# A change to a kernel

A Trainium2 kernel in Tile for eight cores. Each change is traced through the code before it is run; then its result is given, and at the end why.

## The inputs

From the reference program:

~~~python
kernel_name = 'mk_conv_seq_d2_conv_nchw256_cc1be4'
~~~

The reference program's inputs, by name, type and shape, before any split over the cores:

~~~text
x: bfloat16 [32, 256, 32, 32]
L0_conv_Wg: bfloat16 [128, 256]
L0_conv_bg: bfloat16 [128]
L0_conv_Wth: bfloat16 [128, 256]
L0_conv_bth: bfloat16 [128]
L0_conv_Wph: bfloat16 [128, 256]
L0_conv_bph: bfloat16 [128]
L0_conv_Ww: bfloat16 [256, 128]
L0_conv_bw: bfloat16 [256]
L0_conv_gamma: bfloat16 [256]
L0_conv_beta: bfloat16 [256]
L1_conv_weights: bfloat16 [256, 256, 3, 3]
L1_conv_gamma: bfloat16 [256]
L1_conv_beta: bfloat16 [256]
~~~

## The kernel

This version passes the check below.

~~~python
import math
import ml_dtypes
import numpy as np
from concourse import bass, mybir
from concourse.libnrt import (
    PhysicalAddress,
    get_dma_mask_from_physical,
    logical_to_physical_core_id,
)
BF16 = mybir.dt.bfloat16
F16 = mybir.dt.float16
F32 = mybir.dt.float32
AF = mybir.ActivationFunctionType
ALU = mybir.AluOpType
ET = mybir.EngineType
AX = mybir.AxisListType
GROUPS = [list(range(8))]
J = 4
HW = 1024
PW = 34
EPS = 1e-5
G = 4
NPIX = 32 * HW
O_X = 0
O_U = 16384
O_YP = 28672
O_ZZ = 36864
O_REC = 53248
O_P = 36864
O_TH = 69632
O_PH = 73728
O_G = 77824
O_YN = 84064
O_SGN = 90112
O_HS = 99328
O_UP = 108544
O_RAW = 117760
O_A = 127232
O_WY = 136576
O_V = 153664
O_YC = 153664
O_ZERO = 157760
def input_shard_spec():
    return {"x": (("core_a", "core_b", "hbm"), None, None, None)}
def kernel(tc, ins, outs):
    nc = tc.nc
    out = outs[0]
    x_in = ins["x"]
    eye = np.eye(128, dtype=np.float32)
    identb_d = nc.inline_tensor(eye.astype(ml_dtypes.bfloat16), name="c_identb")
    with (
        tc.sbuf_pool(name="misc", bufs=1) as misc,
        tc.sbuf_pool(name="main", bufs=1) as main,
    ):
        xall = main.tile([128, J, 2, HW], BF16, name="x", offset=O_X)
        xt = [xall[:, j] for j in range(J)]
        wsm = misc.tile([128, 3, 256], BF16, name="wsm")
        ww = misc.tile([128, 2, 128], BF16, name="ww")
        identb = misc.tile([128, 128], BF16, name="identb")
        identh = misc.tile([128, 128], F16, name="identh")
        vecb = misc.tile([128, 16], BF16, name="vecb")
        vec = misc.tile([128, 16], F32, name="vec")
        raw = [main.tile([128, 2304], BF16, name=f"raw{h}", offset=O_RAW + h * 4608) for h in range(2)]
        def xview(j):
            return x_in[j].rearrange("(k p) h w -> p k (h w)", p=128)
        nc.gpsimd.dma_start(out=identb[:], in_=identb_d[:, :])
        nc.sync.dma_start(out=wsm[:, 1, :], in_=ins["L0_conv_Wph"][:, :])
        nc.scalar.dma_start(out=wsm[:, 0, :], in_=ins["L0_conv_Wth"][:, :])
        nc.sync.dma_start(out=xt[0][:, 0, :], in_=xview(0)[:, 0, :])
        nc.scalar.dma_start(out=xt[0][:, 1, :], in_=xview(0)[:, 1, :])
        nc.sync.dma_start(out=wsm[:, 2, :], in_=ins["L0_conv_Wg"][:, :])
        with nc.allow_non_contiguous_dma("small vectors"):
            nc.gpsimd.dma_start(out=vecb[:, 0:1], in_=ins["L0_conv_bth"].rearrange("(p o) -> p o", o=1))
        nc.scalar.dma_start(out=ww[:], in_=ins["L0_conv_Ww"].rearrange("(k p) c -> p k c", p=128))
        nc.sync.dma_start(out=xt[1], in_=xview(1))
        wv = ins["L1_conv_weights"].rearrange("(k p) i a b -> k p (i a b)", p=128)
        for h in range(2):
            nc.sync.dma_start(out=raw[h][:], in_=wv[h])
        nc.sync.dma_start(out=xt[2], in_=xview(2))
        nc.sync.dma_start(out=xt[3], in_=xview(3))
        with nc.allow_non_contiguous_dma("small vectors"):
            for c, n in ((4, "L0_conv_gamma"), (6, "L0_conv_beta")):
                nc.sync.dma_start(out=vecb[:, c : c + 2], in_=ins[n].rearrange("(k p) -> p k", p=128))
            for c, n in ((8, "L1_conv_gamma"), (12, "L1_conv_beta")):
                for half in range(2):
                    nc.sync.dma_start(
                        out=vecb[half * 64 : half * 64 + 64, c : c + 4], in_=ins[n].rearrange("(g p) -> p g", p=64)
                    )
        nc.vector.tensor_copy(identh[:], identb[:])
        mhalf = misc.tile([128, 2], F32, name="mhalf")
        nc.gpsimd.memset(mhalf[:], -0.5)
        st1 = misc.tile([128, 2, 9, 6], F32, name="st1")
        mv1 = misc.tile([128, 2, 2, 2], F32, name="mv1")
        sq1 = misc.tile([128, 2, 2], F32, name="sq1")
        rcv1 = misc.tile([128, 8, 8], F32, name="rcv1")
        gl1 = misc.tile([128, 2, 2], F32, name="gl1")
        s1 = misc.tile([128, 2], F32, name="s1")
        t1 = misc.tile([128, 2], F32, name="t1")
        tmp1 = misc.tile([128, 2], F32, name="tmp1")
        nm1 = misc.tile([128, 2], F32, name="nm1")
        asum = misc.tile([128, 2], F32, name="asum")
        asp = misc.tile([128, 2, 2], F32, name="asp")
        asg = misc.tile([128, 4], F32, name="asg")
        en = misc.tile([128, 4], F32, name="en")
        acc2 = misc.tile([128, G, 2, 15], F32, name="acc2")
        acc = acc2[:, :, 0]
        nc.gpsimd.memset(acc2[:], 0.0)
        rsall = misc.tile([128, J, 8, 1], F32, name="rsall")
        inr = misc.tile([128, J * 8], F32, name="inr")
        inrb = misc.tile([128, J * 8], BF16, name="inrb")
        ones = misc.tile([128, 1], BF16, name="ones")
        flag = misc.tile([1, 1], F32, name="flag")
        nc.gpsimd.memset(ones[:], 1.0)
        diag = misc.tile([128, 2, 128], F16, name="diag")
        W1 = misc.tile([128, 3, 2, 64], BF16, name="W1")
        wT = misc.tile([128, 6, 128], BF16, name="wT")
        wwT = misc.tile([128, 2, 128], BF16, name="wwT")
        wyall = main.tile([128, J, 2, HW], F16, name="wy", offset=O_WY)
        wy = [wyall[:, j] for j in range(J)]
        U = main.tile([128, 12, 2, 256], BF16, name="U", offset=O_U)
        sgn = [main.tile([128, 9, 256], BF16, name=f"sgn{h}", offset=O_SGN + h * 4608) for h in range(2)]
        up = [main.tile([128, 2, 3, 256], BF16, name=f"up{h}", offset=O_UP + h * 3072) for h in range(2)]
        e02 = main.tile([128, 2, 3, 256], BF16, name="e02", offset=O_UP + 6144)
        def sign_weights(h, part):
            isl = slice(part * 128, part * 128 + 128)
            nc.scalar.activation(
                sgn[h][:, :, isl].rearrange("p t i -> p i t"),
                raw[h][:].rearrange("p (i t) -> p i t", t=9)[:, isl], AF.Sign,
            )
        def abs_weights(h, part):
            nc.vector.tensor_reduce(
                asp[:, h, part : part + 1], raw[h][:, part * 1152 : part * 1152 + 1152], AX.X, ALU.add,
                apply_absolute_value=True,
            )
            if part == 1:
                nc.vector.tensor_tensor(asum[:, h : h + 1], asp[:, h, 0:1], asp[:, h, 1:2], ALU.add)
        def prep_weights(h):
            nc.gpsimd.tensor_tensor(e02[:, h], sgn[h][:, 0:3], sgn[h][:, 6:9], ALU.add)
            nc.gpsimd.tensor_tensor(up[h][:, 0], e02[:, h], sgn[h][:, 3:6], ALU.add)
            nc.gpsimd.tensor_tensor(up[h][:, 1], e02[:, h], sgn[h][:, 3:6], ALU.subtract)
        def utrans(h, parts):
            for kk in parts:
                src = up[h][:, kk - 1] if kk in (1, 2) else sgn[h][:, kk * 2 : kk * 2 + 3, :]
                nc.sync.dma_start_transpose(
                    out=U[:, kk * 3 : kk * 3 + 3].rearrange("p e k o -> p (e k) o")[:, :, h * 128 : h * 128 + 128],
                    in_=src.rearrange("p e i -> p (e i)"),
                )
        def w1trans():
            nc.sync.dma_start_transpose(
                out=W1[:].rearrange("p e k o -> p (e k) o"),
                in_=sgn[0][0:64, 3:6, :].rearrange("p e i -> p (e i)"),
            )
        with tc.psum_pool(name="psA", bufs=1) as psA:
            def mm(dtype=F32, n=512):
                return psA.tile([128, n], dtype, name="mm", tag="mm", bufs=4)
            zero = main.tile([128, 512], BF16, name="zero", offset=O_ZERO)
            nc.vector.memset(zero[:], 0.0)
            def warm(n):
                ps = mm()
                for _ in range(n):
                    nc.tensor.matmul(ps[:], zero[:, :128], zero[:], start=True, stop=True)
            th, ph, gT, P, yn = {}, {}, {}, {}, {}
            def wtrans(i):
                pw = mm(BF16, 1024)
                for k in range(2):
                    nc.tensor.transpose(pw[:, k * 128 : (k + 1) * 128], wsm[:, i, k * 128 : (k + 1) * 128], identb[:])
                nc.vector.tensor_copy(wT[:, i * 2 : i * 2 + 2, :].rearrange("p a b -> p (a b)"), pw[:, :256])
            def wwtrans():
                pw = mm(BF16, 1024)
                for k in range(2):
                    nc.tensor.transpose(pw[:, k * 128 : (k + 1) * 128], ww[:, k, :], identb[:])
                nc.vector.tensor_copy(wwT[:].rearrange("p a b -> p (a b)"), pw[:, :256])
            pending = []
            def later(evacuate, wait=True):
                if wait:
                    pending.append(evacuate)
                else:
                    evacuate()
            def project(j, wi, n):
                d = ph if wi else th
                if n == 0:
                    o = (O_PH if wi else O_TH) + j % 2 * 2048
                    d[j] = main.tile([128, HW], F16, name=f"{'ph' if wi else 'th'}{j}", offset=o)
                ps = mm()
                for k in range(2):
                    nc.tensor.matmul(
                        ps[:], wT[:, wi * 2 + k, :], xt[j][:, k, n * 512 : (n + 1) * 512],
                        start=(k == 0), stop=(k == 1),
                    )
                dsl = d[j][:, n * 512 : (n + 1) * 512]
                if wi == 0 and j != 1 and j + n != 1:
                    later(lambda: nc.scalar.activation(dsl, ps[:], AF.Identity, bias=vec[:, 0:1]), j > 1)
                elif wi == 0:
                    nc.vector.tensor_scalar_add(dsl, ps[:], vec[:, 0:1])
                else:
                    nc.vector.tensor_copy(dsl, ps[:])
            def project_first():
                for wi, d in ((1, ph), (0, th)):
                    d[0] = main.tile([128, HW], F16, name=f"{'ph' if wi else 'th'}0", offset=O_PH if wi else O_TH)
                ps = [mm(), mm(), mm()]
                for k in range(2):
                    for p, (wi, n) in zip(ps, ((1, 0), (0, 0), (0, 1))):
                        nc.tensor.matmul(
                            p[:], wT[:, wi * 2 + k, :], xt[0][:, k, n * 512 : (n + 1) * 512],
                            start=(k == 0), stop=(k == 1),
                        )
                nc.vector.tensor_copy(ph[0][:, :512], ps[0][:])
                nc.scalar.activation(th[0][:, :512], ps[1][:], AF.Identity, bias=vec[:, 0:1])
                nc.vector.tensor_scalar_add(th[0][:, 512:], ps[2][:], vec[:, 0:1])
            def project_g(j, q):
                if q == 0:
                    gT[j] = main.tile([128, 8, 129], F16, name=f"g{j}", offset=O_G + j % 3 * 2080)
                    nc.gpsimd.memset(gT[j][:, :, 128:129], 1.0)
                ps = mm()
                for t in range(4):
                    m = q * 4 + t
                    for k in range(2):
                        nc.tensor.matmul(
                            ps[:, t * 128 : (t + 1) * 128], xt[j][:, k, m * 128 : (m + 1) * 128], wT[:, 4 + k, :],
                            start=(k == 0), stop=(k == 1),
                        )
                nc.vector.tensor_copy(
                    gT[j][:, q * 4 : q * 4 + 4, :128], ps[:].rearrange("p (t c) -> p t c", c=128)
                )
            def qkv(j):
                return [
                    lambda: project(j, 1, 0), lambda: project(j, 0, 0), lambda: project(j, 0, 1),
                    lambda: project(j, 1, 1), lambda: project_g(j, 0), lambda: project_g(j, 1),
                ]
            def ftile(j, m):
                if m == 0:
                    P[j] = main.tile([128, 8, HW], F16, name=f"P{j}", offset=O_P + (j % 2) * 16384)
                ps = psA.tile([128, HW], F32, name="f", tag="f", bufs=2)
                for n in range(2):
                    nc.tensor.matmul(
                        ps[:, n * 512 : (n + 1) * 512], ph[j][:, m * 128 : (m + 1) * 128],
                        th[j][:, n * 512 : (n + 1) * 512], start=True, stop=True,
                    )
                nc.scalar.activation(P[j][:, m, :], ps[:], AF.Exp)
            ypsum = {}
            def ytile(j, t):
                if t == 0:
                    yn[j] = main.tile([128, 8, 128], F16, name=f"yn{j}", offset=O_YN + (j % 2) * 2048)
                if t % 2 == 0 or (j == J - 1 and t == 7):
                    ypsum[j] = mm()
                ps = ypsum[j]
                o = (t % 2) * 129
                for m in range(8):
                    nc.tensor.matmul(
                        ps[:, o : o + 129], P[j][:, m, t * 128 : (t + 1) * 128], gT[j][:, m, :],
                        start=(m == 0), stop=(m == 7),
                    )
                last = j == J - 1 and t >= 6
                if t % 2 == 1 or last:
                    a = 0 if t % 2 == 0 or not last else 1
                    b = t % 2 + 1
                    v = ps[:, :258].rearrange("p (t c) -> p t c", c=129)[:, a:b]
                    tsl = slice(t - t % 2 + a, t + 1)
                    rs = rsall[:, j, tsl, :]
                    nc.vector.reciprocal(rs, v[:, :, 128:129])
                    nc.vector.tensor_tensor(
                        yn[j][:, tsl, :], v[:, :, :128], rs.broadcast_to([128, b - a, 128]), ALU.mult
                    )
            yc = {}
            def ytrans(j, n, tiles=range(4), eng="v"):
                a, b = tiles[0] * 128, tiles[-1] * 128 + 128
                if tiles[0] == 0:
                    yc[j, n] = main.tile([128, 512], F16, name=f"yc{j}{n}", offset=O_YC + (j * 2 + n) % 4 * 1024)
                if eng == "d":
                    nc.sync.dma_start_transpose(
                        out=yc[j, n][:].rearrange("p (t q) -> p t q", t=4),
                        in_=yn[j][:, n * 4 : n * 4 + 4, :].rearrange("p t c -> p (t c)"),
                    )
                    return
                pt = mm(F16, 1024)
                for t in tiles:
                    nc.tensor.transpose(pt[:, t * 128 : (t + 1) * 128], yn[j][:, n * 4 + t, :], identh[:])
                if eng == "v":
                    nc.vector.tensor_copy(yc[j, n][:, a:b], pt[:, a:b])
                else:
                    nc.scalar.copy(yc[j, n][:, a:b], pt[:, a:b])
            def wyout(j, n):
                for h in range(2):
                    ps = mm()
                    nc.tensor.matmul(ps[:], wwT[:, h, :], yc[j, n][:], start=True, stop=True)
                    nc.vector.bn_stats(st1[:, h, j * 2 + n, :], ps[:])
                    later(lambda h=h, ps=ps: nc.scalar.copy(wy[j][:, h, n * 512 : (n + 1) * 512], ps[:]))
            def fbank(dtype=F32, n=HW):
                return psA.tile([128, n], dtype, name="f", tag="f", bufs=2)
            def wyout_late(j, n, a, b):
                w = b - a
                if w == 512:
                    part = [fbank()[:, :w] for _ in range(2)]
                elif w > 256:
                    part = [mm()[:, :w] for _ in range(2)]
                else:
                    ps = mm()
                    part = [ps[:, h * w : h * w + w] for h in range(2)]
                for h in range(2):
                    nc.tensor.matmul(part[h], wwT[:, h, :], yc[j, n][:, a:b], start=True, stop=True)
                slot = 7 if a else 5 + n * (j * 2 + n == 7)
                def stats(h):
                    if (j, n) == (J - 1, 0):
                        junk = misc.tile([128, 512], F16, name="sq", tag="sq", bufs=1)
                        nc.scalar.activation(
                            wy[j][:, h, :512], part[h], AF.Copy, accum_out=sq1[:, h, 0:1])
                        nc.scalar.activation(junk[:], part[h], AF.Square, accum_out=sq1[:, h, 1:2])
                        if h == 1:
                            nc.gpsimd.tensor_scalar_mul(mv1[:, 1], sq1[:], 1.0 / 3584.0)
                        return
                    nc.vector.bn_stats(st1[:, h, slot, :], part[h])
                    if w > 256:
                        nc.scalar.copy(wy[j][:, h, n * 512 + a : n * 512 + b], part[h])
                    elif h == 1:
                        nc.scalar.copy(
                            wy[j][:, :, n * 512 + a : n * 512 + b], ps[:, : 2 * w].rearrange("p (h c) -> p h c", h=2))
                return lambda: stats(0), lambda: stats(1)
            def in_range():
                r = rsall[:].rearrange("p a b c -> p (a b c)")
                nc.gpsimd.tensor_scalar(inr[:], r, 1.0 / 60000.0, 1.0 / 64.0, ALU.max, ALU.min)
                nc.gpsimd.tensor_tensor(inr[:], inr[:], r, ALU.subtract)
                nc.gpsimd.tensor_tensor(inrb[:], inr[:], inr[:], ALU.mult)
            def count_flag(ps):
                nc.tensor.matmul(ps[0:1, : J * 8], ones[:], inrb[:], start=True, stop=True)
            def set_flag(ps):
                nc.vector.tensor_scalar(
                    inr[0:1, :], ps[0:1, : J * 8], 0.0, 0.0, ALU.not_equal, ALU.add, accum_out=flag[:])
            def shift1(k):
                nc.vector.scalar_tensor_tensor(
                    t1[:, k : k + 1], nm1[:, k : k + 1], s1[:, k : k + 1], vec[:, 6 + k : 7 + k], ALU.mult, ALU.add
                )
            def local_stats():
                for h in range(2):
                    nc.vector.bn_aggr(mv1[:, 0, h, :], st1[:, h, 0:8, :].rearrange("p a b -> p (a b)"))
                nc.vector.tensor_tensor(tmp1[:], mv1[:, 0, :, 0], mv1[:, 0, :, 0], ALU.mult)
                nc.vector.tensor_tensor(mv1[:, 0, :, 1], tmp1[:], mv1[:, 0, :, 1], ALU.add)
            def safe_rest():
                for h in range(2):
                    nc.vector.bn_aggr(sq1[:, h, :], st1[:, h, 8, :])
                nc.vector.tensor_tensor(tmp1[:], sq1[:, :, 0], sq1[:, :, 0], ALU.mult)
                nc.vector.tensor_tensor(sq1[:, :, 1], tmp1[:], sq1[:, :, 1], ALU.add)
                nc.vector.tensor_scalar_mul(mv1[:, 1], sq1[:], 1.0 / 7.0)
            def unsafe():
                return nc.values_load(flag[:].bitcast(mybir.dt.int32), min_val=0, max_val=0x7F800000) != 0
            def safe_attention(scratch, scores):
                o = 158784
                thf = main.tile([128, HW], F32, name="thf", offset=o)
                phf = main.tile([128, HW], F32, name="phf", offset=o + 4096)
                Ps = main.tile([128, HW], F16, name="Ps", offset=o + 8192)
                PT = main.tile([128, 8, 128], F16, name="PT", offset=o + 10240)
                gs = main.tile([128, 8, 128], F16, name="gs", offset=o + 12288)
                ys = main.tile([128, HW], F16, name="ys", offset=o + 14336)
                ycs = main.tile([128, 512], F16, name="ycs", offset=o + 16384)
                xs = main.tile([128, 2, HW], BF16, name="xs", offset=o + 17408)
                tht = main.tile([128, 128], F32, name="tht", offset=o + 21504)
                mx = misc.tile([128, 3], F32, name="mx")
                p0, p1 = scratch[0][:], scratch[1][:]
                p0h = p0.bitcast(F16)
                ps2 = scores[:]
                xf = xall[:].rearrange("p j k n -> p (j k n)")
                wyf = wyall[:].rearrange("p j k n -> p (j k n)")
                stf = st1[:].rearrange("p h a b -> p h (a b)")
                with tc.For_i(0, J) as j:
                    nc.vector.tensor_copy(xs[:].rearrange("p k n -> p (k n)"), xf[:, bass.ds(j * 2048, 2048)])
                    for wi, d in ((0, thf), (1, phf)):
                        for n in range(2):
                            for k in range(2):
                                nc.tensor.matmul(
                                    p0, wT[:, wi * 2 + k, :], xs[:, k, n * 512 : (n + 1) * 512],
                                    start=(k == 0), stop=(k == 1),
                                )
                            nsl = slice(n * 512, (n + 1) * 512)
                            if wi == 0:
                                nc.vector.tensor_scalar_add(d[:, nsl], p0, vec[:, 0:1])
                            else:
                                nc.vector.tensor_copy(d[:, nsl], p0)
                    for m in range(8):
                        for k in range(2):
                            nc.tensor.matmul(
                                p1[:, m % 4 * 128 : m % 4 * 128 + 128],
                                xs[:, k, m * 128 : (m + 1) * 128], wT[:, 4 + k, :],
                                start=(k == 0), stop=(k == 1),
                            )
                        if m % 4 == 3:
                            nc.vector.tensor_copy(gs[:, m - 3 : m + 1, :].rearrange("p t c -> p (t c)"), p1)
                    with tc.For_i(0, HW, 128) as t:
                        nc.vector.tensor_copy(tht[:], thf[:, bass.ds(t, 128)])
                        for n in range(2):
                            nsl = slice(n * 512, (n + 1) * 512)
                            nc.tensor.matmul(ps2[:, nsl], tht[:], phf[:, nsl], start=True, stop=True)
                        nc.vector.tensor_reduce(mx[:, 0:1], ps2, AX.X, ALU.max)
                        nc.vector.tensor_scalar_mul(mx[:, 0:1], mx[:, 0:1], -1.0)
                        nc.scalar.activation(Ps[:], ps2, AF.Exp, bias=mx[:, 0:1], accum_out=mx[:, 1:2])
                        for m in range(8):
                            nc.tensor.transpose(
                                p0h[:, m * 128 : (m + 1) * 128], Ps[:, m * 128 : (m + 1) * 128], identh[:]
                            )
                        nc.vector.tensor_copy(PT[:].rearrange("p a b -> p (a b)"), p0h)
                        for m in range(8):
                            nc.tensor.matmul(p1[:, :128], PT[:, m, :], gs[:, m, :], start=(m == 0), stop=(m == 7))
                        nc.vector.reciprocal(mx[:, 2:3], mx[:, 1:2])
                        nc.vector.tensor_scalar_mul(ys[:, bass.ds(t, 128)], p1[:, :128], mx[:, 2:3])
                    for n in range(2):
                        for t in range(4):
                            q = n * 4 + t
                            nc.tensor.transpose(
                                p0h[:, t * 128 : (t + 1) * 128], ys[:, q * 128 : (q + 1) * 128], identh[:]
                            )
                        nc.vector.tensor_copy(ycs[:], p0h[:, :512])
                        for h in range(2):
                            nc.tensor.matmul(p1, wwT[:, h, :], ycs[:], start=True, stop=True)
                            nc.vector.bn_stats(stf[:, h, bass.ds(j * 12 + n * 6, 6)], p1)
                            if n == 0:
                                nc.vector.bn_stats(st1[:, h, 8, :], p1)
                            else:
                                nc.vector.bn_stats(st1[:, h, 6, :], p1[:, :256])
                                nc.vector.bn_stats(st1[:, h, 7, :], p1[:, 256:])
                            nc.scalar.copy(wyf[:, bass.ds(j * 2048 + (h * HW + n * 512), 512)], p1)
            with tc.manual_schedule(engines={ET.PE, ET.Activation, ET.DVE, ET.SP}):
                nc.scalar.activation(tmp1[:], mhalf[:], AF.Exp)
                warm(6)
                wtrans(1)
                wtrans(0)
                nc.vector.tensor_copy(vec[:, 0:1], vecb[:, 0:1])
                project_first()
                wtrans(2)
                project(0, 1, 1)
                fill = qkv(0)[4:] + [wwtrans] + qkv(1)
                for m in range(8):
                    ftile(0, m)
                    for piece in fill[: 2 if m < 2 else 1]:
                        piece()
                    fill = fill[2 if m < 2 else 1 :]
                abs_weights(0, 0)
                assert not fill
                for j in range(J - 1):
                    fill = {t: [] for t in range(8)}
                    if j + 2 < J:
                        for t, piece in zip((0, 2, 4, 5, 1, 7), qkv(j + 2)):
                            fill[t].append(piece)
                    if j > 0:
                        fill[3].append(lambda: wyout(j - 1, 1))
                    fill[3].append(lambda: ytrans(j, 0, eng="d"))
                    fill[7].append(lambda: wyout(j, 0))
                    if j < 2:
                        fill[7].insert(0, lambda: ytrans(j, 1, eng="d"))
                    if j < 2:
                        fill[1].append(lambda: sign_weights(j, 0))
                        fill[5].append(lambda: sign_weights(j, 1))
                        fill[7].append(lambda: prep_weights(j))
                        fill[7].append(lambda: utrans(j, (0, 3)))
                        if j == 0:
                            fill[7].append(w1trans)
                        fill[4].append(lambda: abs_weights(j, 1))
                    if j > 0:
                        fill[5].append(lambda: utrans(j - 1, (1, 2)))
                    if j == 1:
                        fill[0].append(lambda: abs_weights(1, 0))
                    for t in range(8):
                        ftile(j + 1, t)
                        while pending:
                            pending.pop(0)()
                            if j == 2:
                                break
                        ytile(j, t)
                        for piece in fill[t]:
                            piece()
                j = J - 1
                ytile(j, 0)
                ytrans(j - 1, 1)
                while pending:
                    pending.pop(0)()
                ytile(j, 1)
                ytile(j, 2)
                nc.vector.memset(rcv1[:], 0.0)
                late = wyout_late(j - 1, 1, 0, 512)
                late[0]()
                ytile(j, 3)
                ytile(j, 4)
                late[1]()
                ytile(j, 5)
                ytrans(j, 0, eng="s")
                ytile(j, 6)
                ytile(j, 7)
                in_range()
                ytrans(j, 1, (0, 1, 2), eng="s")
                late = wyout_late(j, 0, 0, 512)
                ytrans(j, 1, (3,), eng="v")
                for piece in late:
                    piece()
                late = wyout_late(j, 1, 0, 384)
                late[0]()
                rest = wyout_late(j, 1, 384, 512)
                flag_ps = mm()
                count_flag(flag_ps)
                late[1]()
                rest[0]()
                set_flag(flag_ps)
                rest[1]()
                local_stats()
                scratch = [mm(), mm()]
                scores = fbank()
                idle = mm()
                nc.tensor.matmul(idle[:], zero[:, :128], zero[:], start=True, stop=True)
                with tc.If(unsafe(), preferred_fallthrough_block=False):
                    safe_attention(scratch, scores)
                    local_stats()
                    safe_rest()
                for _ in range(5):
                    nc.tensor.matmul(idle[:], zero[:, :128], zero[:], start=True, stop=True)
            nc.vector.tensor_copy(vec[:, 4:16], vecb[:, 4:16])
            nc.vector.tensor_scalar_mul(vec[:, 4:6], vec[:, 4:6], math.sqrt(64.0 / 7.0))
            nc.vector.tensor_scalar_mul(vec[:, 8:12], vec[:, 8:12], math.sqrt(NPIX))
            with tc.collective(replica_groups=GROUPS, shared_outs=[rcv1[:]], sems=48) as cc:
                inc = cc.remote_dma_broadcast_einops(
                    rcv1[:], mv1[:].rearrange("p v a b -> p (v a b)"), remote_sem=cc.sems[0], repeat="R p f -> S p R f"
                )
                cc.wait_inc(cc.sems[0], inc, acquire=[rcv1[:]])
            with nc.allow_non_contiguous_dma("small vectors"):
                for half in range(2):
                    for q in range(2):
                        nc.gpsimd.dma_start(
                            out=asg[half * 64 : half * 64 + 64, q::2], in_=asum[q * 64 : q * 64 + 64, :]
                        )
            nc.gpsimd.tensor_scalar_mul(asg[:], asg[:], 1.0 / (2304.0 * math.sqrt(EPS * NPIX)))
            nc.gpsimd.tensor_tensor(asg[:], asg[:], asg[:], ALU.mult)
            with tc.manual_schedule(engines={ET.DVE}):
                nc.vector.tensor_reduce(
                    gl1[:].rearrange("p a b -> p (a b)"), rcv1[:].rearrange("p r (v f) -> p f (r v)", v=2), AX.X, ALU.add
                )
                nc.vector.scalar_tensor_tensor(
                    tmp1[:], gl1[:, :, 0], -7.0 / 64.0, gl1[:, :, 0], ALU.mult, ALU.mult
                )
                nc.vector.tensor_tensor(tmp1[:], tmp1[:], gl1[:, :, 1], ALU.add)
                nc.vector.tensor_scalar(tmp1[:], tmp1[:], 0.0, 64.0 / 7.0 * EPS, ALU.max, ALU.add)
                nc.gpsimd.tensor_tensor(tmp1[:], tmp1[:], mhalf[:], ALU.pow)
                nc.vector.tensor_scalar_mul(nm1[:], gl1[:, :, 0], -7.0 / 64.0)
                nc.vector.tensor_copy(wwT[0:1, 0, 0:1], identb[0:1, 0:1])
                nc.vector.tensor_tensor(s1[:], tmp1[:], vec[:, 4:6], ALU.mult)
        V = {}
        at = {}
        for j in range(J):
            for k in range(2):
                o = (O_A if j < 2 else O_RAW) + (j % 2 * 2 + k) * 2336
                at[j, k] = main.tile([128, PW * PW], BF16, name=f"a{j}{k}", offset=o)
                nc.gpsimd.memset(at[j, k][:], 0.0)
        rec = [main.tile([128, 7, 512], BF16, name=f"rec{i}", offset=O_REC + i * 7168) for i in range(12)]
        zz = main.tile([128, G, J, 512], BF16, name="zz", offset=O_ZZ)
        with tc.psum_pool(name="psB", bufs=1) as psB:
            def bank():
                return psB.tile([128, 512], F32, name="M", tag="M", bufs=8)
            def aview(j, k):
                return at[j, k][:].rearrange("p (h w) -> p h w", w=PW)
            vt = {}
            def normalise(j, k):
                slot = (j * 2 + k) % 3
                if slot == 2:
                    vt[j, k] = misc.tile([128, HW], F16, name="vt", tag="vt", bufs=1)
                else:
                    o = O_YP + 4096 + slot * 2048
                    vt[j, k] = main.tile([128, HW], F16, name=f"vt{j}{k}", offset=o)
                nc.vector.tensor_scalar(
                    vt[j, k][:], wy[j][:, k, :], s1[:, k : k + 1], t1[:, k : k + 1], ALU.mult, ALU.add)
            def residual(j, k):
                z = xt[j][:, k, :]
                nc.vector.tensor_tensor(z, vt[j, k][:], z, ALU.add)
                if j > 0:
                    nc.scalar.activation(
                        aview(j, k)[:, 1:33, 1:33], z.rearrange("p (h w) -> p h w", w=32), AF.Sign)
                for half in range(2):
                    for q in range(2):
                        nc.sync.dma_start(
                            out=zz[half * 64 : half * 64 + 64, k * 2 + q, j, :],
                            in_=xt[j][q * 64 : q * 64 + 64, k, half * 512 : half * 512 + 512],
                        )
            def sign_first():
                zp = {}
                for k in range(2):
                    for n in range(2):
                        zp[k, n] = bank()
                        nc.tensor.matmul(
                            zp[k, n][:], identb[:], xt[0][:, k, n * 512 : (n + 1) * 512], start=True, stop=False)
                for k in range(2):
                    nc.vector.tensor_scalar_mul(diag[:, k, :], identh[:], s1[:, k : k + 1])
                    shift1(k)
                    for n in range(2):
                        nc.tensor.matmul(
                            zp[k, n][:], diag[:, k, :], wy[0][:, k, n * 512 : (n + 1) * 512], start=False, stop=True)
                        nc.scalar.activation(
                            aview(0, k)[:, 1 + n * 16 : 17 + n * 16, 1:33],
                            zp[k, n][:].rearrange("p (h w) -> p h w", w=32), AF.Sign, bias=t1[:, k : k + 1])
            def wino_in(j, k, c, eng):
                if j not in V:
                    V[j] = main.tile([128, 2, 4, 16, PW], BF16, name=f"V{j}", offset=O_V + j * 8704)
                a = aview(j, k)
                d = [a[:, i : i + 31 : 2, :] for i in range(4)]
                p, q, op = ((0, 2, ALU.subtract), (1, 2, ALU.add), (2, 1, ALU.subtract), (1, 3, ALU.subtract))[c]
                eng.tensor_tensor(V[j][:, k, c], d[p], d[q], op)
            def ypt(g, j):
                return main.tile([128, 512], F16, name=f"yp{g}{j}", offset=O_YP + (g % 2) * 4096 + j * 1024)
            yp = {}
            def conv_direct(g, j):
                assert g == 0
                ps = bank()
                i = 0
                for k in range(2):
                    a = aview(j, k)
                    for ky in range(3):
                        for kx in range(3):
                            w = W1[:, kx, k, :] if ky == 1 else U[:, (9 if ky else 0) + kx, k, 0:64]
                            for half in range(2):
                                nc.tensor.matmul(
                                    ps[half * 64 : half * 64 + 64, :], w,
                                    a[:, half * 16 + ky : half * 16 + ky + 16, kx : kx + 32],
                                    start=(i == 0), stop=(i == 17), tile_position=(0, 64 * half),
                                )
                            i += 1
                y = yp[g, j] = ypt(g, j)
                nc.scalar.activation(y[:], ps[:], AF.Copy, accum_out=acc[:, g, 2 * j : 2 * j + 1])
                sq = misc.tile([128, 512], F16, name="sq", tag="sq", bufs=1)
                nc.scalar.activation(sq[:], ps[:], AF.Square, accum_out=acc[:, g, 8 + j : 9 + j])
            M, c1 = {}, {}
            def conv_pe(g, j):
                for pair in ((1, 2), (0, 3)):
                    ps = bank()
                    for o, kk in enumerate(pair):
                        M[g, j, kk] = ps[:, o * 256 : o * 256 + 256]
                        i = 0
                        for k in range(2):
                            for kx in range(3):
                                for half in range(2):
                                    nc.tensor.matmul(
                                        ps[half * 64 : half * 64 + 64, o * 256 : o * 256 + 256],
                                        U[:, kk * 3 + kx, k, g * 64 : g * 64 + 64],
                                        V[j][:, k, kk, half * 8 : half * 8 + 8, kx : kx + 32],
                                        start=(i == 0), stop=(i == 5), tile_position=(0, 64 * half),
                                    )
                                i += 1
                    if pair == (1, 2):
                        c1[g, j] = misc.tile([128, 512], F16, name="c1", tag="c1", bufs=3)
                        nc.scalar.activation(c1[g, j][:], ps[:], AF.Copy, scale=0.5)
            def swap_halves(g):
                for half in range(2):
                    nc.vector.tensor_copy(
                        acc2[half * 64 : half * 64 + 64, g, 1, :], acc2[64 - half * 64 : 128 - half * 64, g, 0, :])
            def conv_out(g, j):
                c = c1[g, j]
                ca = misc.tile([128, 512], F16, name="ca", tag="ca", bufs=1)
                y = yp[g, j] = ypt(g, j)
                yv = y[:].rearrange("p (t r w) -> p t r w", r=2, w=32)
                def r8(ap):
                    return ap.rearrange("p (t w) -> p t w", w=32)
                nc.vector.tensor_tensor(ca[:, :256], c[:, :256], c[:, 256:], ALU.add)
                nc.vector.tensor_tensor(ca[:, 256:], c[:, :256], c[:, 256:], ALU.subtract)
                nc.vector.scalar_tensor_tensor(
                    yv[:, :, 0, :], r8(ca[:, :256]), 0.0, r8(M[g, j, 0]), ALU.add, ALU.add,
                    accum_out=acc[:, g, 2 * j : 2 * j + 1],
                )
                nc.vector.scalar_tensor_tensor(
                    yv[:, :, 1, :], r8(ca[:, 256:]), 0.0, r8(M[g, j, 3]), ALU.add, ALU.subtract,
                    accum_out=acc[:, g, 2 * j + 1 : 2 * j + 2],
                )
                if j == (0 if g else J - 1):
                    sqv = misc.tile([128, 8, 32], F16, name="sqv", tag="sqv", bufs=1)
                    nc.vector.scalar_tensor_tensor(
                        sqv[:], yv[:, :, 1, :], 1.0, yv[:, :, 1, :], ALU.mult, ALU.mult, accum_out=acc[:, g, 14:15])
                    sq = misc.tile([128, 256], F16, name="sq", tag="sqh", bufs=1)
                    nc.scalar.activation(
                        sq[:].rearrange("p (t w) -> p t w", w=32), yv[:, :, 0, :], AF.Square,
                        accum_out=acc[:, g, 8 + j : 9 + j])
                else:
                    sq = misc.tile([128, 512], F16, name="sq", tag="sq", bufs=1)
                    nc.scalar.activation(sq[:], y[:], AF.Square, accum_out=acc[:, g, 8 + j : 9 + j])
            phase = tc.manual_schedule(engines={ET.PE, ET.Activation, ET.DVE, ET.Pool})
            phase.__enter__()
            def wino_all(j):
                for k in range(2):
                    wino_in(j, k, 3, nc.gpsimd)
                for c in (1, 2, 0):
                    for k in range(2):
                        wino_in(j, k, c, nc.vector)
            sign_first()
            halves = [(j, k) for j in range(1, J) for k in range(2)]
            normalise(*halves[0])
            for i in range(4):
                normalise(*halves[i + 1])
                residual(*halves[i])
            nc.vector.reciprocal(en[:], asg[:])
            for d in range(2):
                nc.gpsimd.tensor_scalar_mul(acc[:, :, 12 + d], en[:], 1.0 / 32)
            residual(3, 0)
            conv_direct(0, 0)
            wino_all(1)
            normalise(3, 1)
            residual(3, 1)
            conv_pe(0, 1)
            wino_all(2)
            conv_pe(0, 2)
            wino_all(3)
            for c in (3, 0):
                for k in range(2):
                    wino_in(0, k, c, nc.gpsimd)
            conv_out(0, 1)
            conv_pe(0, 3)
            conv_out(0, 2)
            conv_out(0, 3)
            normalise(0, 0)
            swap_halves(0)
            residual(0, 0)
            order = [1, 2, 3, 0]
            for g in range(G):
                rcv2 = misc.tile([128, 8, 2, 15], F32, name=f"rcv2{g}")
                gl2 = misc.tile([128, 2], F32, name=f"gl2{g}")
                tm2 = misc.tile([128, 2], F32, name=f"tm2{g}")
                s2 = misc.tile([128, 1], F32, name=f"s2{g}")
                t2 = misc.tile([128, 1], F32, name=f"t2{g}")
                slots = [(g * 4 + j) % 12 for j in range(J)]
                if g:
                    swap_halves(g)
                with tc.collective(
                    replica_groups=GROUPS, shared_outs=[rcv2[:]], sems=1, stream="stats"
                ) as cc:
                    inc = cc.remote_dma_broadcast_einops(
                        rcv2[:].rearrange("p r s f -> p r (s f)"), acc2[:, g].rearrange("p s f -> p (s f)"),
                        remote_sem=cc.sems[0], repeat="R p f -> S p R f",
                    )
                    cc.wait_inc(cc.sems[0], inc, acquire=[rcv2[:]])
                with tc.collective(
                    replica_groups=GROUPS, shared_outs=[rec[s][:] for s in slots], sems=2 * J + 2, stream=f"ship{g % 2}",
                    alternate_barrier_sems=True,
                ) as cc:
                    if g + 1 < G:
                        conv_pe(g + 1, order[0])
                    nc.vector.tensor_reduce(
                        gl2[:, 0:1], rcv2[:, :, :, 0:8].rearrange("p r s f -> p (r s) f"), AX.XY, ALU.add
                    )
                    nc.vector.tensor_reduce(
                        gl2[:, 1:2], rcv2[:, :, :, 8:15].rearrange("p r s f -> p (r s) f"), AX.XY, ALU.add
                    )
                    nc.vector.scalar_tensor_tensor(
                        tm2[:, 1:2], gl2[:, 0:1], -1.0 / NPIX, gl2[:, 0:1], ALU.mult, ALU.mult
                    )
                    nc.vector.tensor_scalar(
                        tm2[:, 1:2], tm2[:, 1:2], gl2[:, 1:2], en[:, g : g + 1], ALU.add, ALU.max)
                    nc.gpsimd.tensor_tensor(tm2[:, 1:2], tm2[:, 1:2], mhalf[:, 0:1], ALU.pow)
                    nc.vector.tensor_scalar_mul(tm2[:, 0:1], gl2[:, 0:1], -1.0 / NPIX)
                    nc.vector.tensor_tensor(s2[:], tm2[:, 1:2], vec[:, 8 + g : 9 + g], ALU.mult)
                    nc.vector.scalar_tensor_tensor(
                        t2[:], tm2[:, 0:1], s2[:], vec[:, 12 + g : 13 + g], ALU.mult, ALU.add
                    )
                    for j in order:
                        vb = misc.tile([128, 512], BF16, name="vb", tag="vb", bufs=3)
                        if j % 2 == 1:
                            nc.vector.tensor_scalar(vb[:], yp[g, j][:], s2[:], t2[:], ALU.mult, ALU.add)
                        else:
                            nc.scalar.activation(vb[:], yp[g, j][:], AF.Identity, bias=t2[:], scale=s2[:])
                        o = zz[:, g, j, :]
                        nc.vector.tensor_tensor(o, vb[:], o, ALU.add)
                    ship(tc, cc, out, zz, rec, slots, g, order)
                if g == 0:
                    normalise(0, 1)
                    residual(0, 1)
                    for c in (1, 2):
                        for k in range(2):
                            wino_in(0, k, c, nc.vector)
                if g + 1 < G:
                    for i in range(J):
                        if i + 1 < J:
                            conv_pe(g + 1, order[i + 1])
                        conv_out(g + 1, order[i])
            phase.__exit__(None, None, None)
def ship(tc, cc, out, zz, rec, slots, g, order):
    nc = tc.nc
    csl = slice(g * 64, (g + 1) * 64)
    for arm in tc.SwitchCoreId([ET.Pool, ET.SP], n=128):
        r = arm.logical % 8
        base = arm.logical - r
        phys = [logical_to_physical_core_id(base + q, arm.node_id_4) for q in range(8)]
        masks = [None] + [get_dma_mask_from_physical(phys[q], phys[0]) for q in range(1, 8)]
        bits = [0] + [m.bit_count() for m in masks[1:]]
        near = [q for q in range(1, 8) if bits[q] == 16]
        far = [q for q in range(1, 8) if bits[q] != 16]
        if r == 0:
            cc.wait_entry_barrier(synchronizes=[])
            ov = out.rearrange("(r j) c a b -> j c r (a b)", j=J)
            for j in order:
                eng = nc.sync if j in order[:2] else nc.gpsimd
                eng.dma_start(
                    out=ov[j, csl, 0].rearrange("c (h n) -> h c n", h=2),
                    in_=zz[:, g, j],
                )
            for j in order:
                for q, ranks in enumerate((near, far)):
                    assert ranks == list(range(ranks[0], ranks[-1] + 1))
                    rsl = slice(ranks[0] - 1, ranks[-1])
                    dst = rec[slots[j]][:, rsl]
                    cc.wait_inc(cc.sems[2 * j + q], sum(bits[a] for a in ranks), acquire=[dst])
                    for half in range(2):
                        nc.sync.dma_start(
                            out=ov[j, csl, ranks[0] : ranks[-1] + 1, half * 512 : half * 512 + 512],
                            in_=rec[slots[j]][half * 64 : half * 64 + 64, rsl],
                        )
        else:
            pa = PhysicalAddress.from_phys(phys[0], node_id=arm.node_id_4)
            for j in order:
                cc.remote_dma(
                    rec[slots[j]][:, r - 1, :], zz[:, g, j, :],
                    remote_sem=cc.sems[2 * j + (r in far)], pid=pa.pnc, routing_id=pa.rid,
                    dma_engine_mask=masks[r], local_sem=cc.sems[2 * J + (r in far)],
                )
            cc.wait_inc(
                cc.sems[2 * J + (r in far)], J * bits[r], acquire_for_writing=[zz[:, g]],
                block_collective=(g == G - 1),
            )
~~~

## The check

Each version is built for the chip and then run in the instruction-level simulator with its race detector on. The run must end, and the outputs must be finite and agree with the reference within bounds. A version can fail by a data race, a semaphore race, a deadlock, NaN or inf, wrong values, a read of memory that it has not written, or a refusal by the build. The simulator fills memory that was never written with NaN and refuses most reads of bytes that still belong to an earlier tile. Tile gives a tile its slot at its first write; tiles of one tag take their slots in the order in which the code first writes them, while other ready work may be reordered; a deadlock over slots is found when the kernel is built.

## Change 1, to the kernel above

~~~diff
--- before.py
+++ after.py
@@ -553,7 +553,7 @@
                 return at[j, k][:].rearrange("p (h w) -> p h w", w=PW)
             vt = {}
             def normalise(j, k):
-                slot = (j * 2 + k) % 3
+                slot = 2 if (j, k) == (0, 1) else (j * 2 + k) % 3
                 if slot == 2:
                     vt[j, k] = misc.tile([128, HW], F16, name="vt", tag="vt", bufs=1)
                 else:
@@ -705,11 +705,11 @@
             conv_out(0, 2)
             conv_out(0, 3)
             normalise(0, 0)
-            swap_halves(0)
             residual(0, 0)
             order = [1, 2, 3, 0]
             for g in range(G):
-                rcv2 = misc.tile([128, 8, 2, 15], F32, name=f"rcv2{g}")
+                shape = [128, 8, 2, 15] if g else [128, 2, 8, 15]
+                rcv2 = misc.tile(shape, F32, name=f"rcv2{g}")
                 gl2 = misc.tile([128, 2], F32, name=f"gl2{g}")
                 tm2 = misc.tile([128, 2], F32, name=f"tm2{g}")
                 s2 = misc.tile([128, 1], F32, name=f"s2{g}")
@@ -717,13 +717,25 @@
                 slots = [(g * 4 + j) % 12 for j in range(J)]
                 if g:
                     swap_halves(g)
+                if g == 1:
+                    normalise(0, 1)
+                    residual(0, 1)
                 with tc.collective(
                     replica_groups=GROUPS, shared_outs=[rcv2[:]], sems=1, stream="stats"
                 ) as cc:
-                    inc = cc.remote_dma_broadcast_einops(
-                        rcv2[:].rearrange("p r s f -> p r (s f)"), acc2[:, g].rearrange("p s f -> p (s f)"),
-                        remote_sem=cc.sems[0], repeat="R p f -> S p R f",
-                    )
+                    inc = 0
+                    if g:
+                        inc += cc.remote_dma_broadcast_einops(
+                            rcv2[:].rearrange("p r s f -> p r (s f)"), acc2[:, g].rearrange("p s f -> p (s f)"),
+                            remote_sem=cc.sems[0], repeat="R p f -> S p R f",
+                        )
+                    else:
+                        for dst in range(2):
+                            for src in range(2):
+                                inc += cc.remote_dma_broadcast_einops(
+                                    rcv2[dst * 64 : dst * 64 + 64, src], acc[src * 64 : src * 64 + 64, g, :],
+                                    remote_sem=cc.sems[0], repeat="R p f -> S p R f",
+                                )
                     cc.wait_inc(cc.sems[0], inc, acquire=[rcv2[:]])
                 with tc.collective(
                     replica_groups=GROUPS, shared_outs=[rec[s][:] for s in slots], sems=2 * J + 2, stream=f"ship{g % 2}",
@@ -732,10 +744,10 @@
                     if g + 1 < G:
                         conv_pe(g + 1, order[0])
                     nc.vector.tensor_reduce(
-                        gl2[:, 0:1], rcv2[:, :, :, 0:8].rearrange("p r s f -> p (r s) f"), AX.XY, ALU.add
+                        gl2[:, 0:1], rcv2[:, :, :, 0:8].rearrange("p a b f -> p (a b) f"), AX.XY, ALU.add
                     )
                     nc.vector.tensor_reduce(
-                        gl2[:, 1:2], rcv2[:, :, :, 8:15].rearrange("p r s f -> p (r s) f"), AX.XY, ALU.add
+                        gl2[:, 1:2], rcv2[:, :, :, 8:15].rearrange("p a b f -> p (a b) f"), AX.XY, ALU.add
                     )
                     nc.vector.scalar_tensor_tensor(
                         tm2[:, 1:2], gl2[:, 0:1], -1.0 / NPIX, gl2[:, 0:1], ALU.mult, ALU.mult
@@ -750,7 +762,7 @@
                     )
                     for j in order:
                         vb = misc.tile([128, 512], BF16, name="vb", tag="vb", bufs=3)
-                        if j % 2 == 1:
+                        if j == order[0]:
                             nc.vector.tensor_scalar(vb[:], yp[g, j][:], s2[:], t2[:], ALU.mult, ALU.add)
                         else:
                             nc.scalar.activation(vb[:], yp[g, j][:], AF.Identity, bias=t2[:], scale=s2[:])
@@ -758,8 +770,6 @@
                         nc.vector.tensor_tensor(o, vb[:], o, ALU.add)
                     ship(tc, cc, out, zz, rec, slots, g, order)
                 if g == 0:
-                    normalise(0, 1)
-                    residual(0, 1)
                     for c in (1, 2):
                         for k in range(2):
                             wino_in(0, k, c, nc.vector)
~~~

### Trace

1. Hunks in order.
 - `normalise`: (0,1) goes from slot 1 (main, `O_YP + 6144`) to slot 2, tag `vt`, bufs=1.
 - `swap_halves(0)` is removed, and `rcv2` for g=0 becomes `[128, 2, 8, 15]`.
 - `normalise(0, 1)` and `residual(0, 1)` move from the end of g=0 to g=1, after `swap_halves(1)`. This touches `wy[0]`, `xt[0]`, `zz[:, 2:4, 0]`.
 - The g=0 stats broadcast becomes four 64-partition broadcasts on `cc.sems[0]`, with a summed `inc`.
 - The two reductions only rename axes.
 - `vb`: j=3 moves from DVE to ACT (tag `vb`, bufs=3).

2. Which bytes would `vt[0,1]` have used at its new time? O_YP is 28672. Slot 1 is 28672+4096+2048 = 34816 to 36864. `ypt(1, j)` lies at 32768 + j*1024, so yp[1,2] and yp[1,3] occupy 34816 to 36864. By g=1 they hold live convolution results, since `conv_out(1, *)` runs at the tail of g=0. The old slot would have clashed; the new `slot = 2 if (j, k) == (0, 1)` avoids it. `vt[0,0]` keeps slot 0 (32768 to 34816) and is last read in `residual(0, 0)`, before the loop, hence before yp[1,1] is written at 33792.

3. Can the tag `vt` with one buffer block? Its users in code order are (1,0) with 2%3=2, (2,1) with 5%3=2, and now (0,1). (1,0) is last read by `residual(1,0)`. (2,1) is halves[3], and `residual(*halves[3])` runs at i=3. Both reads are on DVE ahead of the new write, and no third user follows. The size is unchanged at 2048 bytes. The single buffer is free when (0,1) asks for it.

4. Does `wy[0][:, 1]` survive until g=1? wy starts at 136576, so the k=1 half of j=0 is 138624 to 140672. rec[i] starts at 53248 + i*7168; rec[11] covers 132096 to 139264 and overlaps those bytes by 640. Slots are 0..3 at g=0, 4..7 at g=1 (81920 to 110592), 8..11 at g=2. The moved read is therefore before the only collective that lists rec[11] in `shared_outs`. A remote core writes rec[11] only through the g=2 `ship`, and the tile at that address is claimed there after the read in code order. At g=1 the incoming slots stay below 110592. `s1` and `t1` are unwritten after `sign_first`. The read is valid.

5. Is `zz[:, 2:4, 0]` filled in time? For k=1, `k * 2 + q` gives 2 and 3. g=0 and g=1 use `zz[:, 0]` and `zz[:, 1]`, filled by k=0 halves; `residual(0, 0)` is still before the loop. g=2 adds to `zz[:, 2, 0, :]`, after the DMA in code order, and Tile supplies that wait from tile accesses. The DMAs write planes 2 and 3, while the g=0 and g=1 sends read planes 0 and 1. No shared bytes there.

6. Could the moved sync DMAs form a cycle? Those DMAs wait for the DVE add in `residual(0, 1)`, which follows `conv_out(1, 1..3, 0)` and `swap_halves(1)`. `conv_out(1,0)` needs V[0] planes 1 and 2 from `wino_in(0, k, c, nc.vector)`, which stay at g=0's tail and read only `at[0, k]`, written in `sign_first`. None of it needs the g=1 statistics. On rank 0 SP first waits in ship(0) for data the other ranks send from g=0 statistics alone. Nothing in the chain points forward, so the suspicion ends here.

7. Does the removed swap leave any missing sum? Before, each core sent s=0 (own half) and s=1 (other half, through `swap_halves`). Now the loops run (dst,src) = (0,0), (0,1), (1,0), (1,1). For (0,1): `acc[64:128, 0, :]`, shape [64,15], goes to `rcv2[0:64, 1]`, shape [64,8,15], with R=8. For (1,0): `acc[0:64]` goes to `rcv2[64:128, 0]`. Partition p of dst therefore gets src halves p%64 and 64+p%64 from all ranks. The four regions are disjoint and cover 2x2x8x15: nothing in `rcv2` stays unwritten. `acc2[:, 0, 1]` keeps its memset zeros and is no longer read.

8. Are all sent columns written before the send? `acc` is `acc2[:, :, 0]`, zeroed by memset. Columns 0 and 8 come from `conv_direct`, 2..7 and 9..11 from `conv_out`, 12 and 13 from `tensor_scalar_mul(acc[:, :, 12 + d], ...)`, and 14 from `conv_out(0, 3)`. The last are ACT and DVE accumulator outputs. The broadcasts now depend on them directly rather than through the DVE copy; at g>=1 the s=0 half is sent in the same direct way, and the waits are Tile's from the operand accesses. g=0's columns are never rewritten, so a send still in flight meets no writer.

9. Can the shared semaphore be met early? Four broadcasts increment `cc.sems[0]`. The DMA page of the Trainium skill warns that with two DMAs sharing a semaphore, a partial count may be filled by the other's engines. Here the single wait is for `inc`, the sum of all four returns, so no part can stand in for another: the total is reached only when every increment has arrived. The collective has `sems=1` and index 0 only. How the builder forms each return is not in the printed lines; it is used as an integer count in `wait_inc` either way.

10. Are 64-partition operands with crossed halves legal? Both sides put partitions in dim 0, starting at 0 or 64, with a contiguous last dim of 15 floats. The SBUF page of the Trainium skill takes partitions from dim 0, and the later steps of 15 and 1 elements stay in the row. DMA does not tie source partitions to destination partitions: the `asg` DMAs already cross halves.

11. Do the reductions cover both layouts? For g=0, a=2 has stride 120 and b=8 has stride 15, and 8*15=120, so (a b) merges to 16 steps of 15. For g>=1, a=8 has stride 30 and b=2 has stride 15, which also merges to 16. Columns 0:8 and 8:15 are the innermost in both. The en term is 16*2*en/32 = en, unchanged. Only float order differs.

12. Does `vb` rotate safely? Order is 1,2,3,0. j=1 is made on DVE, then 2, 3, 0 on ACT. The fourth `vb` needs j=1's slot, released by DVE's add for j=1, which waits on nothing from ACT's later work. ACT with `bias=t2[:], scale=s2[:]` takes [128,1] operands and is already used for even j; yp[g,3] is an F16 SBUF tile. j=0 starts on ACT after j=3, with no ring between the engines.

13. Weighing: the riskiest new access is the g=0 crossed broadcast into `rcv2`, closed by `cc.wait_inc(cc.sems[0], inc, acquire=[rcv2[:]])` with the summed count. The next is the late read of `wy[0][:, 1]` near rec[11], closed by the slot rule, which delays rec[11] to g=2. What remains is a builder limit on the four smaller broadcasts that no printed line shows. The forecast is a pass.

Verdict before the run: it passes the check (chance of passing: 83 in 100).

### Result

The version passed the check.

## Why change 1 passed

A near version deadlocked:

~~~text
concourse.bass_interp.DeadlockException: Deadlock detected!
Tile vt01_2801 (needed by I-2802, InstTensorScalarPtr from kernel.py::562) is waiting for a slot of tag 'offset=34816 bytes=2048 bufs=1 align_bytes=32' of pool 'main' (bufs=1); live tiles on the bytes of that tag's free slots: yp12_2717, yp13_2777.
Tile M_4143 (needed by I-4144, InstMatmult from kernel.py::632) is waiting for a slot of tag 'M' (without tag= or offset=, a tile's tag is its name) of pool 'psB' (bufs=8); all of that tag's slots are held by M_2843, M_3913, M_3940, M_3973, M_4000, M_4033, M_4060, M_4116.
[cut]
~~~

From that version to this one:

~~~diff
--- before.py
+++ after.py
@@ -554,5 +554,5 @@
             vt = {}
             def normalise(j, k):
-                slot = (j * 2 + k) % 3
+                slot = 2 if (j, k) == (0, 1) else (j * 2 + k) % 3
                 if slot == 2:
                     vt[j, k] = misc.tile([128, HW], F16, name="vt", tag="vt", bufs=1)
~~~

The riskiest point is the scratch tile for the moved `normalise(0, 1)`. By the old formula it takes slot 1, at 28672 + 4096 + 2048 = 34816, for 2048 bytes. `ypt(1, j)` lies at 32768 + 1024·j, so yp[1,2] and yp[1,3] fill exactly 34816 to 36864.

At its old place, the end of g=0's own block, `normalise(0, 1)` came before `conv_out(1, order[i])`. Now it comes after, so both tiles are live. Their last readers are the ACT `activation` calls into `vb` at g=1. Those calls need `s2` and `t2`, which DVE computes after `normalise(0, 1)` in its manual order. DVE would wait for readers that wait for DVE.

The near version's message names this pair: vt01 waits for the slot at offset 34816, and the live tiles are yp12 and yp13. The full M banks in its second line are likely a consequence. The rule that a tile needs free bytes at its first write is Tile's, shown by the message.

`slot = 2 if (j, k) == (0, 1)` moves the tile to tag `vt`, whose last user, (2,1), was read by `residual(2, 1)` long before. In the four half broadcasts, `cc.wait_inc(cc.sems[0], inc, acquire=[rcv2[:]])` makes reads of `rcv2` wait for the summed count.

The trace in hindsight. The forecast was right. Steps 2 and 3 decided it: step 2 found the exact overlap with yp[1,2] and yp[1,3], and step 3 showed that tag `vt` is free. Step 2 did not follow the old slot to its outcome, which the near run shows to be a deadlock found at build.



Step 9 rested on unseen returns of the broadcast call. The settled count is 16 for each repeat push to a destination that is not Shared and 32 for a Shared one, and the single wait takes the sum of four. The pass settles in the simulator the builder's acceptance of the four 64-partition broadcasts, the late read of `wy[0]` beside rec[11], and the `vb` rotation. Chip behaviour is not run.

To carry over. When a block that writes a fixed-offset scratch tile is moved later in a manual schedule, list the tiles that have since become live on those bytes, and check whether their last readers need work that the same engine does after the moved write.
